# A change to a kernel

A Trainium2 kernel in raw Bass. Each change is traced through the code before it is run; then its result is given, and at the end why.

## The inputs

From the reference program:

~~~python
kernel_name = 'mk_flamingo_gated_d1_seqx_r4_2bcc33'
~~~

The reference program's inputs, by name, type and shape:

~~~text
x: float32 [8, 256, 512]
ctx_2048: float32 [8, 256, 512]
mask_Bx1x2048_fk1: float32 [8, 1, 512]
g_xattn: float32 [1]
g_ffn: float32 [1]
L0_xattn_Wq: float32 [256, 256]
L0_xattn_bq: float32 [256]
L0_xattn_Wk: float32 [256, 256]
L0_xattn_bk: float32 [256]
L0_xattn_Wv: float32 [256, 256]
L0_xattn_bv: float32 [256]
L0_ffn_Wr: float32 [32, 512]
L0_ffn_U: float32 [32, 512, 16]
L0_ffn_V: float32 [32, 16, 512]
L0_ffn_attr: float32 [32, 32]
L0_ffn_Wa: float32 [1, 32]
~~~

## The kernel

This version passes the check below. Parts that the changes do not touch are left out, as marked.

~~~python
import concourse.bass as bass
from concourse import mybir
from contextlib import ExitStack
F32 = mybir.dt.float32
F32R = mybir.dt.float32r
ALU = mybir.AluOpType
ACT = mybir.ActivationFunctionType
AX_X = mybir.AxisListType.X
B, C, T = 8, 256, 512
D = 16
HG = 4
NG = 4
NT = T // 128
NC = C // 128
# ... lines 15 to 36 left out
def build(nc, x, ctx_, mask, mask_cols, mask_quads, g_x, g_f, wqT, wkT, wvT, bq, bk, bv, wu, v2, attr, wa, out):
    with ExitStack() as st_:
# ... lines 39 to 50 left out
        wq_lo, wq_hi = sb("wq_lo", [128, NC, C], F32R), sb("wq_hi", [128, NC, C], F32R)
# ... lines 52 to 75 left out
        xn_hi, xn_lo = sb("xn_hi", [128, NC, T], F32R), sb("xn_lo", [128, NC, T], F32R)
# ... lines 77 to 146 left out
        def parts_of(b, ct, hi, lo, place):
            if isinstance(b, int) and b == 0 and ct == 1:
                return first_second_half[place:place + 2]
# ... lines 150 to 158 left out
        max_banks = st_.enter_context(nc.psum_tensor("max_banks", [128, 3, 512], F32))
        max_bank = [max_banks[:, i] for i in range(3)]
        exp_banks = st_.enter_context(nc.psum_tensor("exp_banks", [128, 2, 512], F32))
        pv_bank = bank("pv_bank")
        pair_banks = st_.enter_context(nc.psum_tensor("pair_banks", [128, 2, 512], F32))
        bankA, bankB = pair_banks[:, 0], pair_banks[:, 1]
# ... lines 165 to 192 left out
        q_proj, k_proj, v_proj = sem("q_proj"), sem("k_proj"), sem("v_proj")
# ... lines 194 to 201 left out
        xn_done, xn_hi_done, ctx_hi_done, h_done = (
            sem(n) for n in ("xn_done", "xn_hi_done", "ctx_hi_done", "h_done"))
        q_biased, k_biased, q_hi_done, k_hi_done = (
            sem(n) for n in ("q_biased", "k_biased", "q_hi_done", "k_hi_done"))
# ... lines 206 to 228 left out
        def wait_apart(eng, place, *waits):
            for s, value in waits:
                wait(eng, s, value)
            eng.memset(carrier[0:1, place:place + 1], 0.0)
# ... lines 233 to 239 left out
        def max_bank_of(g, u):
            return max_bank[MAX_BANKS[g * UNITS + u]]
# ... lines 242 to 473 left out
        def _(pool):
# ... lines 475 to 502 left out
            def low_xn(b, ct):
                pool.wait_ge(xn_hi_done, b * 2 + (ct + 1))
                low_part(pool, xn_lo[:, ct], x_sb[:, ct], xn_hi[:, ct], xn_split)
# ... lines 506 to 594 left out
            def mask_q(b, ct):
                pool.wait_ge(q_biased, b * 2 + (ct + 1))
# ... lines 597 to 739 left out
        def _(act):
# ... lines 741 to 750 left out
            def high_xn(b, ct):
                act.wait_ge(xn_done, b * 2 + (ct + 1))
                wait(act, q_proj, b * 2)
                act.activation(xn_hi[:, ct], x_sb[:, ct], ACT.Copy).then_inc(xn_hi_done, 1)
# ... lines 755 to 762 left out
            def bias_q(b, ct, bank=bankB):
# ... lines 764 to 768 left out
                act.activation(qf[:], bank[:], ACT.Identity, bias=bq_sb[:, ct:ct + 1], scale=0.25)\
                   .then_inc(q_biased, 1)
            def bias_k(b, ct, bank=bankB):
# ... lines 772 to 792 left out
            def copy_second_v(b):
                act.wait_ge(v_proj, b)
                wait(act, v_ready, b * NG)
                act.activation(v_biased[:, 2:4], bankB.rearrange("p (s c) -> p s c", s=2), ACT.Copy)\
# ... lines 797 to 819 left out
            high_weights(q_consts, 32, wq_sb, wq_hi[:], wq_hi_done)
            bias_k(0, 0, bankA)
# ... lines 822 to 831 left out
            bias_k(0, 1, bankA)
# ... lines 833 to 841 left out
            act.activation(first_max_T[:], bankA[0:2 * UNITS, 0:128], ACT.Copy).then_inc(first_max_copied, 1)
# ... lines 843 to 848 left out
            def body(b, first, last, inputs_left):
                hW, hX, hY = b * 2 - 2, b * 2 - 1, b * 2
                for n in range(SLOTS):
                    g, s = divmod(n, NT)
                    if n == 2 and first:
                        bias_q(b + 1, 0, bankA)
# ... lines 855 to 860 left out
                    if n == 7 and not last:
                        bias_q(b + 1, 1, bankA)
                        bias_k(b + 1, 1, bankB)
# ... lines 864 to 875 left out
                    if n == 14 and inputs_left:
                        bias_q(b + 2, 0, bankA)
                        bias_k(b + 2, 0, bankB)
# ... lines 879 to 881 left out
                    if n == 2 and first:
                        bias_k(b + 1, 0, bankB)
# ... lines 884 to 925 left out
            act.activation(zT[:], bankA[:], ACT.Copy).then_inc(zT_copied, 1)
            exp_scores(B * 2 - 1)
        @block.vector
        def _(dve):
# ... lines 930 to 998 left out
            def split_hT(h):
                dve.wait_ge(hT_hi_done, h + 1)
                dve.tensor_tensor(hT_lo[:], bankA[:], hT_hi[:].bitcast(F32), ALU.subtract).then_inc(hT_split, 1)
# ... lines 1002 to 1050 left out
            low_part(dve, xn_lo[:, 0], x_sb[:, 0], xn_hi[:, 0], xn_split)
# ... lines 1052 to 1054 left out
            low_part(dve, xn_lo[:, 1], x_sb[:, 1], xn_hi[:, 1], xn_split)
            dve.wait_ge(wq_hi_done, 1)
            low_part(dve, wq_lo[:], wq_sb, wq_hi[:], wq_split)
# ... lines 1058 to 1062 left out
            dve.wait_ge(q_biased, 1)
# ... lines 1064 to 1174 left out
            def last_hT(h):
                dve.wait_ge(h_T, h + 1)
                dve.wait_ge(ffn_in, h)
                dve.tensor_copy(hT_hi[:], bankA[:]).then_inc(hT_hi_done, 1)
                split_hT(h)
            def last_scores(h):
                dve.wait_ge(ffn_in, h + 1)
                dve.wait_ge(z_done, h)
                dve.tensor_copy(hU[:, PAD:PAD + E_], max_bank[0][:, 0:E_]).then_inc(hU_done, 1)
# ... lines 1184 to 1190 left out
            def last_z(h):
# ... lines 1192 to 1194 left out
                for bank, start, s0, s1 in ((max_bank[0], E_, 0, E_FIRST), (max_bank[1], 0, E_FIRST, E_)):
                    count = s1 - s0
                    dve.tensor_tensor(z[:, s0 * R:s1 * R].rearrange("p (s r) -> p s r", r=R),
                                      bank[:, start:start + count * R].rearrange("p (s r) -> p s r", r=R),
                                      gs[:, s0:s1].unsqueeze(2).to_broadcast([128, count, R]), ALU.mult)\
                       .then_inc(z_done, 1)
            def last_zT(h):
                dve.wait_ge(z_T, h + 1)
                dve.wait_ge(ffn_out, h)
                dve.tensor_copy(zT_hi[:], bankA[:]).then_inc(zT_hi_done, 1)
                dve.wait_ge(zT_hi_done, h + 1)
                dve.tensor_tensor(zT_lo[:], bankA[:], zT_hi[:].bitcast(F32), ALU.subtract).then_inc(zT_split, 1)
            def last_add(h):
                dve.wait_ge(ffn_out, h + 1)
                dve.wait_ge(y_stored, h * 16)
                dve.tensor_tensor(y[:], bankB[:], xp_last[:], ALU.add).then_inc(y_done, 1)
# ... lines 1211 to 1237 left out
        def _(pe):
            released = {"A": (z_done, 0), "B": (z_done, 0)}
            banks = {"A": bankA, "B": bankB}
# ... lines 1241 to 1269 left out
            def tiles(parts, count, cols=slice(None)):
                return [[t[:, c, cols] for c in range(count)] for t in parts]
            def column_tiles(parts):
                return [[t[:, k * 128:(k + 1) * 128] for k in range(NT)] for t in parts]
            def project_q(b, ct, name="B"):
                pe.wait_ge(xn_split, b * 2 + 2)
                take(name, q_biased, b * 2 + (ct + 1))
                product(banks[name][:], tiles((wq_hi, wq_lo), NC, slice(ct * 128, (ct + 1) * 128)),
                        tiles((xn_hi, xn_lo), NC), q_proj)
            def project_k(b, ct, name="B"):
                pe.wait_ge(ctx_split, b * 2 + 2)
                take(name, k_biased, b * 2 + (ct + 1))
                product((bankA if name == "A" else bankB)[:], tiles((wk_hi, wk_lo), NC, slice(ct * 128, (ct + 1) * 128)),
# ... lines 1283 to 1289 left out
            def project_qk(b, ct, phase):
                if phase == 0:
                    pe.wait_ge(xn_split, b * 2 + 2)
                    pe.wait_ge(ctx_split, b * 2 + 2)
                    take_pair((q_biased, b * 2 + ct + 1), (k_biased, b * 2 + ct + 1))
                cols = slice(ct * 128, (ct + 1) * 128)
                sides = (((wq_hi, wq_lo), (xn_hi, xn_lo)), ((wk_hi, wk_lo), (ctx_hi, ctx_lo)))
                terms = [(lambda i, rows, c=c, a=a: sides[i][0][a][rows, c, cols], lambda i, rows, c=c, r=r: sides[i][1][r][rows, c])
                         for c in range(NC) for a, r in ((0, 0), (0, 1), (1, 0))]
                row_tiles(phase, (bankA, bankB), terms, qk_half, b * 2 + ct - 1, (q_proj, k_proj))
# ... lines 1300 to 1325 left out
                    wait(pe, max_done, (b * NG + g) * UNITS + (v + 1 - max_bank_age(g, v)))
                    rows = slice(e * 64, e * 64 + K_MAX)
                    pe.matmul(max_bank_of(g, v)[:], qa[rows, g, p, tt * 128:(tt + 1) * 128], ka[rows, g, p],
                              start=True, stop=True).then_inc(max_logits, 1)
            def exp_pair(b, g, s, p, last):
                if s == 0 and p == 0:
                    pe.wait_ge(max_loaded[g], b * 32 + (32 if g else 64))
                n = g * NT + s
                pair = ((b * NG + g) * NT + s) * PAIRS + p
                if isinstance(b, int) and b == 0 and n == 0 and p == 0:
                    pe.wait_ge(v_biased_done, 2)
                if two_pairs(n - 1, last):
                    pe.wait_ge(exp_done, pair - 1)
                elif p and two_pairs(n, last):
                    pe.wait_ge(max_done, B * NG * UNITS)
                else:
                    wait(pe, exp_done, pair)
                banks = logit_banks(n, p, last)
                for e in range(2):
                    rows = slice(e * 64, e * 64 + K_EXP)
                    pe.matmul(banks[:, e], ka[rows, g, p, s * 128:(s + 1) * 128], qa[rows, g, p],
                              start=True, stop=True).then_inc(exp_logits, 1)
            def probs_v(b, g, s):
                G = b * NG + g
                pe.wait_ge(exp_done, (G * NT + s + 1) * PAIRS)
                if s == 0:
                    pe.wait_ge(v_ready, G + 1)
                    wait(pe, pv_T, G)
                for j in range(HG):
                    mm = pe.matmul(pv_bank[32 * j:32 * j + 32], v_ext[:, g, s, j], probs[:, s % 2, j],
                                   start=(s == 0), stop=(s == NT - 1), skip_group_check=True)
                mm.then_inc(pv_step, 1)
            def transpose4(dst, tiles, done):
                for k in range(NT):
                    mm = pe.transpose(dst[:, k * 128:(k + 1) * 128], tiles(k), ident[:])
                mm.then_inc(done, 1)
            def turn_rows(src, start, done):
                pe.matmul(pair_banks[:, 0, start:start + 64], wq_hi[0:64, 0, 0:128], wq_hi[0:64, 0, 0:64], start=True, stop=True)
                for k in range(NT):
                    for r in range(2):
                        rows = slice(r * 64, r * 64 + 64)
                        mm = pe.transpose(pair_banks[:, r, start + k * 64:start + (k + 1) * 64],
                                          src[rows, k * 128:(k + 1) * 128], ident[rows, rows])
                mm.then_inc(done, 1)
            def transpose_h(h):
                pe.wait_ge(h_done, h + 1)
                take_pair((hT_copied, h + 1))
                turn_rows(h_sb, 0, h_T)
            def transpose_z(h):
                pe.wait_ge(z_done, h + 1)
                take_pair((zT_copied, h + 1))
                turn_rows(z, HALF, z_T)
            def ffn_first(h, phase):
                if phase == 0:
                    pe.wait_ge(hT_split, h + 1)
                    pe.wait_ge(wu_split, NT)
                    take_pair((hU_done, h + 1))
                terms = [(lambda i, rows, k=k, a=a: a[rows, k * 128:(k + 1) * 128],
                          lambda i, rows, k=k, r=r: r[rows, k, i * FHALF:(i + 1) * FHALF])
                         for k in range(NT) for a, r in ((hT_hi, wu_hi), (hT_hi, wu_lo), (hT_lo, wu_hi))]
                row_tiles(phase, (bankA[:, 0:FHALF], bankB[:, 0:FHALF]), terms, ffn_first_half, h + 1, (ffn_in, None))
            def ffn_second(h, phase):
                if phase == 0:
                    pe.wait_ge(zT_split, h + 1)
                    pe.wait_ge(v2_split, NT)
                    take_pair((y_done, h + 1))
                terms = [(lambda i, rows, k=k, a=a: a[rows, k * 128:(k + 1) * 128],
                          lambda i, rows, k=k, r=r: r[rows, k, i * HALF:(i + 1) * HALF])
                         for k in range(NT) for a, r in ((zT_hi, v2_hi), (zT_hi, v2_lo), (zT_lo, v2_hi))]
                row_tiles(phase, (bankA[:, 0:HALF], bankB[:, 0:HALF]), terms, ffn_second_half, h + 1, (ffn_out, None))
            def low_last_product(dst, lhs, rhs, low_ready, done):
                (lhs_hi, lhs_lo), (rhs_hi, rhs_lo) = lhs, rhs
                count = len(lhs_hi)
                for k in range(count):
                    pe.matmul(dst, lhs_hi[k], rhs_hi[k], start=(k == 0), stop=False)
                    pe.matmul(dst, lhs_hi[k], rhs_lo[k], start=False, stop=False)
                pe.wait_ge(*low_ready)
                for k in range(count):
                    mm = pe.matmul(dst, lhs_lo[k], rhs_hi[k], start=False, stop=(k == count - 1))
                mm.then_inc(done, 1)
# ... lines 1406 to 1414 stand in the diff
                take("B", q_biased, 1)
                for n, (c, w, r) in enumerate(steps):
                    if n == 0:
                        pe.wait_ge(wq_hi_done, 1)
                    if n in (0, 2):
                        pe.wait_ge(xn_split, c + 1)
                    if n == 4:
                        pe.wait_ge(wq_split, 1)
                    mm = pe.matmul(bankB[:], w[:, c, 0:128], r[:, c], start=(n == 0), stop=(n == len(steps) - 1))
                mm.then_inc(q_proj, 1)
            pe.wait_ge(wk_split, 1)
            project_k(0, 0, "A")
            project_first_q()
            project_k(0, 1, "A")
            project_q(0, 1)
# ... lines 1430 to 1437 stand in the diff
            pe.transpose(bankA[0:2 * UNITS, 0:128], neg_max_parts[:].bitcast(F32), ident[:]).then_inc(first_max_turned, 1)
            for m in range(EARLY):
                max_pair(0, 1, m)
            pe.wait_ge(padded, 2)
            def body(b, first, last, inputs_left):
                hV, hW, hX, hY = b * 2 - 3, b * 2 - 2, b * 2 - 1, b * 2
                second = isinstance(b, int) and b == 1
                if first:
                    pair_free[:] = [(first_max_copied, 1), (q_biased, 2)]
                elif second:
                    pair_free[:] = [(hT_copied, 1)]
                else:
                    pair_free[:] = [(y_done, hV + 1)]
                for n in range(SLOTS):
                    g, s = divmod(n, NT)
                    maxima(b, n, 0, first, last)
                    exp_pair(b, g, s, 0, last)
                    if two_pairs(n, last):
                        exp_pair(b, g, s, 1, last)
                    if s or g or not first:
                        probs_v(*((b, g) if s else before(b, g)), (s - 1) % NT)
                    if n == 7 and not (first or last):
                        transpose_z(hW)
                    if n == 14 and not (first or last):
                        transpose_z(hX)
                    if not two_pairs(n, last):
                        maxima(b, n, 1, first, last)
                        exp_pair(b, g, s, 1, last)
                        maxima(b, n, 2, first, last)
                    if n in (0, 1) and first:
                        project_qk(b + 1, 0, n)
                    if n == 0 and not (first or second):
                        ffn_second(hV, 1)
                    if n in (1, 2) and not first:
                        ffn_first(hW, n - 1)
                    if n in (3, 4) and not last:
                        project_v(b + 1, n - 3)
                    if n in (5, 6) and not last:
                        project_qk(b + 1, 1, n - 5)
                    if n == 7 and not (first or last):
                        transpose_h(hX)
                    if n == 4 and last:
                        transpose_h(hX)
                    if n == 5 and last:
# ... lines 1482 to 1487 stand in the diff
                        ffn_second(hW, n - 8)
                    if n in (10, 11) and not (first or last):
                        ffn_first(hX, n - 10)
                    if n == 11 and last:
                        transpose_z(hX)
                    if n in (12, 13) and last:
                        ffn_first(hY, n - 12)
                    if n in (12, 13) and inputs_left:
                        project_qk(b + 2, 0, n - 12)
                    if n == 10 and last:
                        transpose_h(hY)
                    if n == 14 and not last:
                        transpose_h(hY)
                    if n in (14, 15) and last:
                        ffn_second(hX, n - 14)
                    if n == 15 and not (first or last):
                        ffn_second(hX, 0)
            batches(pe, body)
            h = B * 2 - 1
            probs_v(B - 1, NG - 1, NT - 1)
# ... lines 1508 to 1520 stand in the diff
            pe.wait_ge(zT_hi_done, h)
            z_hi, z_lo = column_tiles((zT_hi, zT_lo))
            terms = [(z_hi[k], v) for k in range(NT) for v in (v2_hi[:, k], v2_lo[:, k])]
            low_terms = [(z_lo[k], v2_hi[:, k]) for k in range(NT)]
            for n, (a, r) in enumerate(terms[:4]):
                pe.matmul(bankB, a, r, start=(n == 0), stop=False)
            pe.wait_ge(hT_hi_done, h + 1)
            for n in range(2):
                low_last_product(max_bank[n][:, 0:FHALF], column_tiles((hT_hi, hT_lo)),
                             tiles((wu_hi, wu_lo), NT, slice(n * FHALF, (n + 1) * FHALF)), (hT_split, h + 1), ffn_in)
            for a, r in terms[4:]:
                pe.matmul(bankB, a, r, start=False, stop=False)
            pe.wait_ge(zT_split, h)
            for n, (a, r) in enumerate(low_terms):
                mm = pe.matmul(bankB, a, r, start=False, stop=(n == NT - 1))
            mm.then_inc(ffn_out, 1)
            pe.wait_ge(z_done, h + 2)
            pe.wait_ge(hT_split, h + 1)
            transpose4(bankA, lambda k: z[:, k * 128:(k + 1) * 128], z_T)
            pe.wait_ge(zT_hi_done, h + 1)
            pe.wait_ge(exp_done, SLOTS * B * PAIRS)
            for n in range(2):
                low_last_product(exp_banks[:, n, 0:HALF], column_tiles((zT_hi, zT_lo)),
                             tiles((v2_hi, v2_lo), NT, slice(n * HALF, (n + 1) * HALF)), (zT_split, h + 1), ffn_out)
def kernel(**inputs):
    import numpy as np
    import concourse.bacc as bacc
    from concourse.bass_utils import run_bass_kernel_spmd
    a = {k: np.asarray(v) for k, v in inputs.items()}
    def column_tiles(v):
        return v.reshape(-1, 128).T
    def by_channel(v):
        return v.reshape(v.shape[:-1] + (NC, 128 // D, D)).swapaxes(-1, -2).reshape(v.shape)
    named = {
        "x": a["x"].reshape(B * C, T),
        "ctx": a["ctx_2048"].reshape(B * C, T),
        "mask": a["mask_Bx1x2048_fk1"],
        "mask_cols": column_tiles(a["mask_Bx1x2048_fk1"].reshape(-1)),
        "mask_quads": np.tile(a["mask_Bx1x2048_fk1"].reshape(-1, 32).T, (4, 1)),
        "g_x": a["g_xattn"],
        "g_f": a["g_ffn"],
        "wqT": by_channel(a["L0_xattn_Wq"].T),
        "wkT": by_channel(a["L0_xattn_Wk"].T),
        "wvT": a["L0_xattn_Wv"].T,
        "bq": column_tiles(by_channel(a["L0_xattn_bq"])),
        "bk": column_tiles(by_channel(a["L0_xattn_bk"])),
        "bv": a["L0_xattn_bv"],
        "wu": np.concatenate([a["L0_ffn_Wr"].T, a["L0_ffn_U"].transpose(1, 0, 2).reshape(T, E_ * R)], axis=1),
        "v2": a["L0_ffn_V"].reshape(E_ * R, T),
        "attr": a["L0_ffn_attr"],
        "wa": a["L0_ffn_Wa"],
    }
    nc = bacc.Bacc("TRN2", target_bir_lowering=False, num_devices=1)
    arrays, aps = {}, []
    for name, v in named.items():
        v = np.ascontiguousarray(v)
        arrays["in_" + name] = v
        aps.append(nc.dram_tensor("in_" + name, v.shape, mybir.dt.from_np(v.dtype), kind="ExternalInput").ap())
    out = nc.dram_tensor("out_0", (B * C, T), F32, kind="ExternalOutput").ap()
    build(nc, *aps, out)
    r = run_bass_kernel_spmd(nc, [arrays], core_ids=[0])
    return r.results[0]["out_0"].reshape(B, C, T)
~~~

## The check

Each version is built for the chip and then run in the instruction-level simulator with its race detector on. The run must end, and the outputs must be finite and agree with the reference within bounds. A version can fail by a data race, a semaphore race, a deadlock, NaN or inf, wrong values, a read of memory that it has not written, or a refusal by the build. The simulator fills memory that was never written with NaN and refuses most reads of bytes that still belong to an earlier tile.

## Change 1, to the kernel above

~~~diff
--- before.py
+++ after.py
@@ -1406,9 +1406,9 @@
             def maxima(b, n, i, first, last):
                 for mb, mg, m in max_share(b, n, i, first, last):
                     max_pair(mb, mg, m)
-            def keep_running(count):
+            def keep_running(count, place):
                 for n in range(count):
-                    pe.matmul(max_bank[2], wq_hi[:, 0, 0:128], xn_hi[:, 0], start=True, stop=True)
+                    pe.matmul(place, wq_hi[:, 0, 0:128], wq_hi[:].rearrange("p c o -> p (c o)"), start=True, stop=True)
             def project_first_q():
                 steps = [(c, w, r) for c in range(NC) for w, r in ((wq_hi, xn_hi), (wq_hi, xn_lo))]
                 steps += [(c, wq_lo, xn_hi) for c in range(NC)]
@@ -1430,8 +1430,11 @@
             pe.wait_ge(wv_split, 1)
             project_first_v(0)
             project_first_v(1)
+            pe.wait_ge(q_biased, 2)
             for m in range(PAIR_UNITS):
                 max_pair(0, 0, m)
+                if m >= 2:
+                    keep_running(1, bankB)
             pe.wait_ge(ident_ready, 7)
             pe.wait_ge(max_parts, 1)
             take("A", first_max_copied, 1)
@@ -1482,6 +1485,9 @@
                         transpose_z(hW)
                     if n in (6, 7) and last:
                         ffn_first(hX, n - 6)
+                    if n in (8, 9, 10, 11) and first:
+                        pe.wait_ge(q_biased, 4)
+                        keep_running(4, bankA)
                     if n in (8, 9) and not (first or last):
                         ffn_second(hW, n - 8)
                     if n in (8, 9) and last:
@@ -1508,13 +1514,13 @@
             pe.wait_ge(z_done, h)
             pe.wait_ge(y_done, h - 1)
             transpose4(bankA, lambda k: z[:, k * 128:(k + 1) * 128], z_T)
-            keep_running(3)
+            keep_running(3, max_bank[2])
             pe.wait_ge(pv_summed, B * NG)
-            keep_running(8)
+            keep_running(8, max_bank[2])
             pe.wait_ge(xp_done, h + 1)
-            keep_running(3)
+            keep_running(3, max_bank[2])
             pe.wait_ge(stats2_done, h + 1)
-            keep_running(4)
+            keep_running(4, max_bank[2])
             pe.wait_ge(h_done, h + 1)
             pe.wait_ge(zT_copied, h)
             transpose4(bankA, lambda k: h_sb[:, k * 128:(k + 1) * 128], h_T)
~~~

### Trace

**Step 1. Hunks.**
- Hunk 1: `keep_running(count, place)` gains a destination. Its moving operand changes from `xn_hi[:, 0]` to all of `wq_hi`, flattened to `p (c o)`.
- Hunk 2: after `project_first_v(1)` PE waits on `q_biased` 2. Each `max_pair(0, 0, m)` with m >= 2 is then followed by one dummy matmul into `bankB`.
- Hunk 3: in slots 8, 9, 10 and 11 of the first body, PE waits on `q_biased` 4 and issues four dummy matmuls into `bankA`.
- Hunk 4: the four tail calls pass `max_bank[2]`, the bank that was hard coded before.

**Step 2. Is the new operand legal, and is it written?** `wq_hi` is `[128, NC, C]` = [128, 2, 256] in F32R, so the flattened view is [128, 512] with unit step. The stationary part is [128, 128]. The output is [128, 512] fp32, or 2048 bytes per partition, which is exactly one bank. The Trainium skill's PSUM page gives that as the limit for one matmul. `bankA`, `bankB` and `max_bank[2]` are each one 512-column row of a PSUM tensor, so all three shapes match.

The writer is `high_weights(q_consts, 32, wq_sb, wq_hi[:], wq_hi_done)`, which names the whole tensor. PE passes `pe.wait_ge(wq_hi_done, 1)` in `project_first_q`, before any call of `keep_running`. No printed line writes `wq_hi` again. Its values are finite weights, so the dummy product does not bring in NaN. Dropping `xn_hi` also removes a read of a buffer that is rewritten each batch.

**Step 3. Prologue: who still needs `bankB`?** The order on PE is `project_first_q` (batch 0, ct 0, `bankB`, `q_proj` 1), `project_k(0, 1, "A")`, `project_q(0, 1)` (`bankB`, `q_proj` 2), then the wait on `wv_split` 1, the two first-v projections, and the new wait. The readers of the two q products are `bias_q(0, 0)` and `bias_q(0, 1)` on ACT, whose activations increment `q_biased` to 1 and 2. Increments attached to the reading instructions fire on their completion. After `q_biased >= 2` both reads are over, so the dummy write to `bankB` neither races with them nor collides with them in the bank.

**Step 4. Can first-v data be sitting in `bankB`?** The body of `project_first_v` is left out. `copy_second_v(b)` reads `bankB`, but it waits for `v_proj >= b`, and `project_v(b + 1, ...)` first runs in slots 3 and 4 of batch 0, so it concerns batches from 1 on. For the first v the printed guard is `pe.wait_ge(v_biased_done, 2)`, placed in `exp_pair` just before its first write of `exp_banks`. The initial release list of the pair is `[(first_max_copied, 1), (q_biased, 2)]`: A is released by the max copy and B by the q bias. That list names no v reader for `bankB`. The printed lines therefore place the first v outside the pair, though the destination line itself is not visible. This stays the residual uncertainty.

**Step 5. Can the wait on `q_biased` 2 hang?** It needs `bias_q(0, 1)`, fed by `project_q(0, 1)`, which PE has already issued. The bias may need `qf` freed by masking of ct 0, which comes from `q_biased` 1. No visible prerequisite comes from a later PE instruction. `max_pair(0, 0, ...)` is the first work after the wait, and the max of group 0 needs q from ct 0 only, so the wait may cost time. It does not form a printed cycle.

**Step 6. Next use of `bankB`.** The loop runs m = 0 and 1 with no dummy, and from m = 2 there is one after each unit. `max_pair` writes two of the three `max_banks`, and the turned maximum goes to `bankA`. The next `bankB` write is `project_qk(1, 0, 0)` in slot 0, also on PE. The tensor-engine page of the Trainium skill states that MATMULs start and complete in program order, so the dummy cannot land on top of the real product. The dummy uses all 128 rows, so a later half-array tile shares rows with it; it is not a disjoint row tile that could run beside it. The `has_written` bits are set by the dummy, as they were by `project_q(0, 1)`, so the group meets the same bit state as before.

**Step 7. Slots 8 to 11: what is in `bankA`?** For b = 0, `project_qk(1, 0)` runs in slots 0 and 1, `project_v(1)` in 3 and 4, and `project_qk(1, 1)` in 5 and 6. The last one takes the pair, then leaves q in `bankA` and k in `bankB`. The q reader is `bias_q(b + 1, 1, bankA)` in ACT's slot 7. The counts are (0,0)=1, (0,1)=2, (1,0)=3 and (1,1)=4. Value 4 is exactly the release of `bankA`. The k in `bankB` may still be unread, but the dummies do not touch that bank. `row_tiles` swaps banks between its phases, and both phases are over once `q_proj` has let the bias start.

**Step 8. Other users of `bankA` in those slots.** `transpose_z(hW)`, `ffn_second(hW, n - 8)` and `ffn_first(hX, n - 10)` all carry `not (first or last)` or `last`. `transpose_h(hX)` in slot 7 does too. With `first` true, nothing else fills the pair until `project_qk(2, 0, 0)` in slot 12, which follows the sixteen dummies on PE. Its ACT reader is `bias_q(b + 2, 0, bankA)` at slot 14, after its own `q_proj` count. `transpose_h(hY)` comes at slot 14 through `take_pair`. No real result is lost between 8 and 12.

**Step 9. Could the wait on 4 close a cycle with the exp pipeline?** In slot 8 PE has already issued `exp_pair` for both pairs before the new wait. The second one needs `exp_done` 17, so ACT has finished an exp of slot 8. In ACT's stream that lies after the slot 7 bias, if the exps follow their slot's biases as the printed layout suggests. Even if they do not, the bias depends on `q_proj` 4 from slot 6 and on masking of earlier q. All of that is issued before the wait. In slots 9 to 11 it is already met; `q_biased` 5 needs slot 12, so no other increment stands in for the fourth.

**Step 10. Row-tile neighbours.** In slot 11 the full-array dummies follow half-array exp matmuls in `exp_banks`, a different bank. In slot 12, rows 0-63 go to `bankA` and rows 64-127 to `bankB`. Both halves overlap the dummy's rows, and phase 1, which crosses the banks, has `qk_half`. The rule against two different row tiles in one bank at once is not broken.

**Step 11. Tail.** All four old calls now name `max_bank[2]`, so the destination and output width are unchanged. `max_bank[0]` and `max_bank[1]` serve the last products. No caller with the old one-argument form appears in the printed PE code.

**Step 12. Weighing.** No printed access is left unordered. The riskiest new access is the dummy write to `bankA` in slot 8, over the q product of batch 1. It is closed by `pe.wait_ge(q_biased, 4)` together with the increment on `bias_q(b + 1, 1, bankA)`. The prologue write to `bankB` is closed by `pe.wait_ge(q_biased, 2)`, with the unseen first-v destination as the remaining doubt. The forecast is a pass.

Verdict before the run: it passes the check (chance of passing: 88 in 100).

### Result

The version passed the check.

## Why change 1 passed

A near version failed with a data race:

~~~text
RaceCondition: Single-core race (core 0)
WRITE(xn_hi) without proper synchronization with prior op READ(xn_hi) which is PE instruction #323, but this WRITE is only synchronized with PE instructions through #319.
Prior Instruction I-4729 :  PE Matmult out=[dt.float32@pair_banks_set:[[1024, 128], [1, 512]]] in=[dt.float32r@xn_hi_set:[[1024, 128], [1, 512]], dt.float32r@wq_hi_set:[[512, 128], [1, 128]]] start_tensor_calc=True stop_tensor_calc=True tile_size=(128, 128) tile_position=(0, 0) 
[cut]
~~~

From that version to this one:

~~~diff
--- before.py
+++ after.py
@@ -1409,5 +1409,5 @@
             def keep_running(count, place):
                 for n in range(count):
-                    pe.matmul(place, wq_hi[:, 0, 0:128], xn_hi[:, 0], start=True, stop=True)
+                    pe.matmul(place, wq_hi[:, 0, 0:128], wq_hi[:].rearrange("p c o -> p (c o)"), start=True, stop=True)
             def project_first_q():
                 steps = [(c, w, r) for c in range(NC) for w, r in ((wq_hi, xn_hi), (wq_hi, xn_lo))]
~~~

The place where this could most easily have broken is the read side of the added dummy matmuls. `xn_hi` is rewritten for each batch by `high_xn`, whose only printed wait for PE's reads is `wait(act, q_proj, b * 2)`. The increments of `q_proj` sit on the real projections. A dummy matmul issued after them carries none, so that wait does not cover its read.

The near version had `xn_hi[:, 0]` as the moving operand. Its message names a WRITE of `xn_hi` against a PE read by a matmul whose stationary operand is `wq_hi` and whose output is in `pair_banks`. PE instruction #323 did the read, and the write was ordered only through #319. The message does not name the writer; it is likely the ACT copy in `high_xn`.

This version keeps the dummies and streams `wq_hi[:].rearrange("p c o -> p (c o)")`. Its printed writer is `high_weights`, and PE waits on `wq_hi_done` 1 before the first dummy, so no later printed write needs ordering. In the old kernel the dummy matmuls read `xn_hi` only in the tail calls, after the printed batch loop.

On the write side, `pe.wait_ge(q_biased, 2)` and `pe.wait_ge(q_biased, 4)` order the dummies after the q bias reads. The deciding rule, that a reuse wait must cover every read, comes from the code and the message.

On a chip. No chip run of this version is shown, and a pass in the simulator leaves that open.

The trace in hindsight. The forecast was right. Step 2 decided it: it traced `wq_hi` to one printed writer and noted that the change drops a read of a buffer "rewritten each batch". It did not follow that remark to the `q_proj` wait in `high_xn`, and step 12 ranked the `bankA` write as the riskiest access instead. Step 4 (destination of the first v), step 5 (which q the first maxima need), step 7 (the swap of banks), step 9 (ACT's order of exps and biases) and step 10 (which rows go to which bank) rested on left-out lines. The pass settles the doubts of steps 4, 5 and 9 for the simulator: no race or hang was reported.

To carry over. When filler matmuls are added to a loop, check their source operands as well as their destination bank: a buffer that is rewritten after the filler is safe only if that write is ordered after the filler's read too, while a buffer written once needs only its first write ordered.
